# A change to a kernel

A Trainium2 kernel in raw Bass. Each change is traced through the code before it is run; then its result is given, and at the end why.

## The inputs

From the reference program:

~~~python
kernel_name = 'mk_decoder_postln_d1_seqx_r2_cdb7c6'
~~~

The reference program's inputs, by name, type and shape:

~~~text
x: float32 [4, 1024, 512]
ctx_1024: float32 [4, 1024, 512]
L0_attn_wq: float32 [512, 512]
L0_attn_bq: float32 [512]
L0_attn_wk: float32 [512, 512]
L0_attn_bk: float32 [512]
L0_attn_wv: float32 [512, 512]
L0_attn_bv: float32 [512]
L0_attn_wo: float32 [512, 512]
L0_attn_bo: float32 [512]
L0_attn_pw1: float32 [3, 256, 512]
L0_attn_pb1: float32 [3, 256]
L0_attn_pw2: float32 [3, 16, 256]
L0_attn_pb2: float32 [3, 16]
L0_attn_sw1: float32 [256, 512]
L0_attn_sb1: float32 [256]
L0_attn_sw2: float32 [3, 256]
L0_attn_sb2: float32 [3]
L0_xattn_W_Q: float32 [16, 512, 32]
L0_xattn_W_K: float32 [16, 512, 32]
L0_xattn_W_V: float32 [16, 512, 32]
L0_xattn_g_w: float32 [512, 512]
L0_xattn_g_b: float32 [512]
L0_xattn_out_w: float32 [512, 512]
L0_xattn_out_b: float32 [512]
L0_ffn_clip_x: float32 [1]
L0_ffn_clip_down: float32 [1]
L0_ffn_w_gate: float32 [1408, 512]
L0_ffn_w_up: float32 [1408, 512]
L0_ffn_w_down: float32 [512, 1408]
~~~

## The kernel

This version passes the check below. Parts that the changes do not touch are left out, as marked.

~~~python
from contextlib import ExitStack
import numpy as np
import concourse.bass as bass
from concourse import mybir
F32 = mybir.dt.float32
F16 = mybir.dt.float16
BF16 = mybir.dt.bfloat16
ALU = mybir.AluOpType
ACT = mybir.ActivationFunctionType
AXX = mybir.AxisListType.X
P = 128
B, L, D, H, HD = 4, 1024, 512, 16, 32
NT = L // P
I = 1408
IT = I // P
XS = 16.0
WS = 1024.0
US = 1.0 / (XS * WS)
# ... lines 19 to 25 left out
UNITS = [(b, g) for b in range(B) for g in range(4)]
HALVES = [(b, hf) for b in range(B) for hf in range(2)]
# ... lines 28 to 32 left out
    def wait_ge(self, sem, n):
        if n > self.past.get(id(sem), 0):
            self.past[id(sem)] = n
            self.eng.wait_ge(sem, n)
class Slots:
    def __init__(self, n):
        self.n, self.i, self.busy = n, -1, set()
        self.at, self.before, self.now, self.turn = {}, {}, [None] * n, {}
    def take(self, key):
        n = self.n
        assert len(self.busy) < n, key
        self.i = next(j % n for j in range(self.i + 1, self.i + 1 + n) if j % n not in self.busy)
        self.busy.add(self.i)
        self.at[key], self.before[key], self.now[self.i] = self.i, self.now[self.i], key
        self.turn[key] = 1 + sum(1 for k in self.at if self.at[k] == self.i and k != key)
# ... lines 48 to 51 left out
    for it in plan:
# ... lines 53 to 67 left out
class Phase:
    def __init__(self, nc, name):
        self.nc, self.name, self.ctx, self.own = nc, name, ExitStack(), []
    def sem(self, n):
        self.own.append(self.nc.alloc_semaphore(name=f"{self.name}_{n}"))
        return self.own[-1]
    def sems(self, names):
        return [self.sem(n) for n in names.split()]
    def sb(self, n, shape, dt):
        return self.ctx.enter_context(self.nc.sbuf_tensor(f"{self.name}_{n}", shape, dt))
# ... lines 78 to 90 left out
class Flow:
    def __init__(self):
        self.now, self.made, self.later = 0.0, 0, []
        self.order = {e: [] for e in ("SP", "ACT", "DVE", "POOL", "PE")}
        self.free = {e: 0.0 for e in self.order}
# ... lines 96 to 98 left out
    def put(self, engine, item, length, end=None, ok=None, begin=None, tail=0.17):
        self.ready[engine].append((item, length, end, ok, begin, tail))
    def after(self, wait, step):
        self.made += 1
        self.later.append((self.now + wait, self.made, step))
    def start(self, engine, piece):
        item, length, end, _, begin, tail = piece
# ... lines 106 to 108 left out
        self.free[engine] = self.now + length
# ... lines 110 to 143 left out
            self.now, _, step = self.later.pop(0)
            step()
# ... lines 146 to 152 stand in the diff
CAP = {"sc": 3, "max": 4, "qk": 2, "v": 2, "wo": 2, "rv": 2}
RV, RV0, RVSTEP = range(NT), 14.6, 0.22
LATE, FINAL = (B - 1, 1), (B - 1, 0)
def half_ahead(b, qb):
    return (b, 1) if qb == 0 else (b - 1, 0) if b else None
def attention_plan():
    flow = Flow()
    flow.alone = ("splitx", "nwlo")
    put, after = flow.put, flow.after
    bk, ob, pf = Slots(7), Slots(1), Slots(NP)
    stage, on, xt = Slots(2), Slots(2), Slots(4)
    ctx = Slots(4)
    done, adder = set(), {}
    V, S, M, Q, W, R = [], [], [], [], [], []
    held = {}
    def has(*keys):
        return all(k in done for k in keys)
    def room(slots):
        return len(slots.busy) < slots.n
# ... lines 172 to 181 left out
    def pe_item(stream, place, item, length, end, ok=None, begin=None, tail=0.25):
        stream.append((place, (item, length, end, ok, begin, tail)))
    def product(stream, places, kind, key, ok, end):
        work = (kind, *key)
# ... lines 186 to 189 left out
    def qk(u, n, hf, places):
        b, g = UNITS[u]
        key = (b, g, n, hf)
# ... lines 193 to 200 stand in the diff
            give_bank(work)
            for j in range(4):
                put("SP", ("stack", u, n, hf, j), 1.9, lambda j=j: after(1.3, lambda: done.add(("stack", u, n, hf, j))),
# ... lines 204 to 206 left out
        work = ("v", b, t)
# ... lines 208 to 213 left out
    def res(b, qb, k, place):
        key = (b, qb, k)
        def landed():
            put("POOL", ("res", *key), 1.21, lambda: done.add(("res", *key)), lambda: has("bvo"))
# ... lines 218 to 220 left out
    def wo(b, qb, k, places):
        work = ("wo", b, qb, k)
# ... lines 223 to 235 left out
        def scale():
# ... lines 237 to 247 left out
    def maxima(u, j, qt, hf, place):
        n = min(512, (qt + 1) * P - hf * 512)
        work = ("max", u, j, qt, hf)
# ... lines 251 to 263 left out
        pe_item(M, place, work, 0.000458 * n,
                lambda: put("DVE", work, 0.07 + 0.00104 * n + (0.18 if qt // 4 == hf else 0.0), out, lambda: not u or has(("nm2", u - 1))),
                lambda: bank_ok("max") and has(("stack", u, "q", qt // 4, j), ("stack", u, "k", hf, j), "init"),
                lambda: take_bank(work))
    def score(u, qb, j, kt, place):
        key = (u, qb, j, kt)
# ... lines 270 to 276 stand in the diff
                pv(u, qb, kt)
        pe_item(S, place, work, 0.000458 * n + (0.06 if kt >= 4 * qb else 0.0), made,
# ... lines 279 to 295 left out
    def add(u, qb, j, kt):
        key = (u, qb, j, kt)
        n = width(kt, qb)
        if kt == 1:
            load = {e: max(flow.free[e] - flow.now, 0) + sum(p[1] for p in flow.ready[e]) for e in ("POOL", "DVE")}
            adder[key[:3]] = "add.d" if load["POOL"] > load["DVE"] + DVESPARE else "add.p"
        kind = adder[key[:3]]
        def out():
            done.add(("add", *key))
            pf.give(key)
            if kt == 4 * qb + 3 and has(*(("add", u, qb, i, kt) for i in range(4))):
                sums(u, qb)
        put("POOL" if kind == "add.p" else "DVE", (kind, *key), 0.12 + 0.00212 * n if kind == "add.p" else 0.15 + 0.0012 * n, out,
            lambda: kt == 1 or has(("add", u, qb, j, kt - 1)))
    def sums(u, qb):
        work = ("sum", u, qb)
# ... lines 312 to 322 left out
    def loadx(b, k, place):
        key = ("x", b, k)
        def landed():
            put("ACT", ("splitx", b, k), 1.0, lambda: put("DVE", ("splitx", b, k), 1.15, parted),
                lambda: has(("qk", b - 1, 3, "q", 0), ("v", b - 1, NT - 1)))
# ... lines 328 to 335 left out
        key = ("m", b, k)
# ... lines 337 to 344 left out
    def next_weight(n, i, place):
        key = ("nw", n, i)
        def landed():
            if RNAMES[n] == "WV":
                put("DVE", ("nwmean", n, i), 2.5, split)
            else:
                split()
        def split():
# ... lines 353 to 357 left out
    def context(t, place):
        key, work = ("c", t), ("rv", t)
        def landed():
            put("ACT", ("splitc", t), 0.65, lambda: put("DVE", ("splitc", t), 0.75, parted),
                lambda: t < 2 or room(ctx) and has(*(("stack", LAST, n, hf, j) for n in "kq" for hf in range(2) for j in range(4))),
                lambda: t > 1 and ctx.take(key))
# ... lines 364 to 373 left out
    def policy(r):
        def step(i):
            if i == POL:
                return
            item = ("pol", r, i)
            def ended():
# ... lines 380 to 383 left out
            if i in (2, 6):
                put("ACT", item, 1.6, ended)
            elif i in (1, 3, 9):
                def made():
                    put("DVE", item, 0.4, lambda: (give_bank(item), ended()))
# ... lines 389 to 395 stand in the diff
        def made():
# ... lines 397 to 414 stand in the diff
                split(item[1:])
            elif item[0] == "loadw1":
                split(("w1", 0))
                split(("w1", 1))
            elif item[0] == "loadx0":
                k = item[1]
                def lo():
                    done.add(("splitx", 0, k))
                    if k == 3:
                        done.add(("splitx", 0))
# ... lines 425 to 432 stand in the diff
    begin()
    bias()
# ... lines 435 to 441 stand in the diff
        steps = [(qb, j, kt) for qb in (1, 0) for kt in range(4 * qb + 4) for j in range(4)]
        for i, (qb, j, kt) in enumerate(steps):
# ... lines 444 to 462 left out
    Q.sort(key=lambda v: v[0])
# ... lines 464 to 472 left out
        for first in V:
# ... lines 474 to 487 left out
    num = {}
    for e in flow.order:
        for it, n in numbered(flow.order[e]).items():
            assert num.setdefault(it, n) == n or it[0] == "pol", it
    return flow.order, flow.yields, num, adder, dict(bk=bk, ob=ob, pf=pf, stage=stage, on=on, xt=xt, ctx=ctx)
def attention_phase(nc, A, x1d, share, keep, vr, cth, x1_out):
    ph = Phase(nc, "a")
    sb = ph.sb
    order, yields, num, adder, slots = attention_plan()
    bk, ob, pf, stage, on, xt, ctx = (slots[n] for n in ("bk", "ob", "pf", "stage", "on", "xt", "ctx"))
# ... lines 498 to 501 left out
    Wh = {n: sb(f"{n}h", [P, 4, D], F16) for n in ("wv", "wo")}
    Wl = {n: sb(f"{n}l", [P, 4, D], F16) for n in ("wv", "wo")}
    Wh["wq"], Wl["wq"] = halves[8:10]
    Wh["wk"], Wl["wk"] = sb("wkh", [P, 4, D], F16), sb("wkl", [P, 4, D], F16)
    wsum = sb("wsum", [P, 32], F32)
    xmh = sb("xmh", [P, 4, 8], F16)
    sw2, pw2 = sb("sw2", [P, 2, 3], F32), sb("pw2", [P, 6, 16], F32)
    b1 = sb("b1", [P, 8], F32)
# ... lines 510 to 516 stand in the diff
    Qs = [sb(f"Qs{i}", [P, 4, L], F16) for i in range(2)]
    Ks = [sb(f"Ks{i}", [P, 4, L], F16) for i in range(2)]
# ... lines 519 to 521 left out
    Pf = [sb(f"P{i}", [P, 512], F32) for i in range(NP)]
# ... lines 523 to 531 left out
    xtb, late = keep.rows, [Ks[(LAST - 1) % 2][:, j, :].bitcast(F32) for j in range(4)]
    st, ag = sb("st", [P, 4, 6], F32), sb("ag", [P, 4, 2], F32)
    sd, rs, mr = sb("sd", [P, 4], F32), sb("rs", [P, 4], F32), sb("mr", [P, 4], F32)
    xm = sb("xm", [P, 4, 4], F32)
# ... lines 536 to 547 stand in the diff
    w1_in = ph.sems("w1a_in w1b_in")
    x_in, xt_in = ph.sems("x_in0 x_in1"), ph.sems("xt_in0 xt_in1 xt_in2 xt_in3")
    late_in, late_out = ph.sems("late_in0 late_in1 late_in2 late_in3"), ph.sems("late_out0 late_out1 late_out2 late_out3")
# ... lines 551 to 557 stand in the diff
        "w_hi x_hi qk_act oc_act p_exp neg_act o_hi pol_act sd_act nw_hi")
    w_lo, nw_lo, xm_dve, max_dve, nm2_dve, qk_lo, sum_dve, ri_dve, rr_dve, rt_dve, o_dve, wo_dve, bn_dve, ag_dve, rs_dve = ph.sems(
        "w_lo nw_lo xm_dve max_dve nm2_dve qk_lo sum_dve ri_dve rr_dve rt_dve o_dve wo_dve bn_dve ag_dve rs_dve")
    tn_act, pol_dve, cast_dve, init_dve, ws_dve = ph.sems("tn_act pol_dve cast_dve init_dve ws_dve")
    eps_pool, init_pool, add_pool, o_lo, res_pool = ph.sems("eps_pool init_pool add_pool o_lo res_pool")
    add_dve, x_lo, v_act, bvo_mm, bo_dve = ph.sems("add_dve x_lo v_act bvo_mm bo_dve")
# ... lines 564 to 572 stand in the diff
        return late[k] if (b, qb) == LATE else xtb[xt.at[(b, qb, k)]]
    def stage_free(key):
        if key[0] == "m":
            return xm_dve, num[("sumx", *key[1:])]
# ... lines 577 to 581 left out
    def after(key):
        k = bk.before[key]
# ... lines 584 to 590 stand in the diff
    def added(u, qb, j, kt):
        kind = adder[(u, qb, j)]
# ... lines 593 to 602 left out
        prior = pf.before[key]
# ... lines 604 to 607 left out
    def sync(sp):
        w = Passed(sp)
        for it in order["SP"]:
# ... lines 611 to 637 stand in the diff
            elif kind in ("loadx", "loadm"):
                b, k = key
# ... lines 640 to 642 left out
                sp.dma_start(stageb[i][:, :], A["xT"][b, k * P:(k + 1) * P, :]).then_inc(x_in[i], 16)
# ... lines 644 to 655 left out
            elif kind == "stack":
# ... lines 657 to 661 left out
                dst = (Qs if n == "q" else Ks)[u % 2]
# ... lines 663 to 665 left out
            elif kind == "woout":
# ... lines 667 to 669 left out
                sp.dma_start(x1d[r0:r0 + P, :], rows_of(*key)[:, :]).then_inc(
                    late_out[k] if (b, qb) == LATE else x1_out[xt.at[key]], 16)
        for k in range(4):
            w.wait_ge(late_out[k], 16)
    def scalar(act):
# ... lines 675 to 681 stand in the diff
                    w.wait_ge(w1_in[i], 32)
                    act.activation(w1h[:, 2 * i:2 * i + 2, :], w1st[i], ACT.Copy, scale=WS).then_inc(w_hi, 1)
                else:
                    w.wait_ge(w_in[n], 16)
                    act.activation(Wh[n][:, :, :], wst[WST[n]], ACT.Copy, scale=WS).then_inc(w_hi, 1)
# ... lines 687 to 721 left out
            elif kind == "rv":
# ... lines 723 to 725 left out
                act.activation(vr[:, t, :], bank_of(it)[:, :], ACT.Copy, scale=US).then_inc(rv_act, 1)
            elif kind == "pol":
# ... lines 728 to 737 stand in the diff
                    act.activation(lg[0:b1_ - b0, 0:51], le[0:b1_ - b0, 0:51], ACT.Exp).then_inc(pol_act, 1)
            elif kind == "v":
                b, t = key
                w.wait_ge(v_mm, num[it])
                if b == 0:
                    w.wait_ge(x_lo, 4)
                    w.wait_ge(xm_dve, 4)
                elif b == 1:
                    w.wait_ge(w_lo, 6)
                else:
                    w.wait_ge(pv_mm, num[("pv", 4 * (b - 2) + 3, 0, 3)])
                act.activation(V[b % 2][:, t, :], bank_of(it)[:, :], ACT.Copy, scale=US * XS).then_inc(v_act, 1)
            elif kind == "qk":
                b, g, n, hf = key
# ... lines 752 to 762 stand in the diff
                        w.wait_ge(*stacked(u - 1, n, hf, j))
                act.activation(parts[n][0][:, cs], pb[:, :], ACT.Identity, bias=bias, scale=scale)
                act.activation(pb[:, :], pb[:, :], ACT.Identity, bias=bias, scale=scale).then_inc(qk_act, 1)
            elif kind == "maxend":
                u = key[0]
                w.wait_ge(nm_mm, num[it])
                if u:
                    w.wait_ge(neg_in, 16 * u)
                act.activation(nmT[:, :], bank_of(it)[0:32, 0:P], ACT.Copy, scale=-1.0).then_inc(neg_act, 1)
# ... lines 772 to 774 left out
            elif kind == "res":
                b, qb, k = key
                r0 = b * L + (4 * qb + k) * P
                if (b, qb) == LATE:
                    w.wait_ge(max_mm, num[("max", LAST - 1, 3, 7, 0)])
                    w.wait_ge(sc_mm, num[("sc", LAST - 1, 0, 3, 3)])
                    act.dma_start(late[k], A["x"][r0:r0 + P, :]).then_inc(late_in[k], 16)
                else:
# ... lines 783 to 785 left out
                    w.wait_ge(cast_dve, 3)
                    act.dma_start(xtb[i][:, :], A["x"][r0:r0 + P, :]).then_inc(xt_in[i], 16)
# ... lines 788 to 796 stand in the diff
                w.wait_ge(pv_mm, num[("pv", u, qb, 4 * qb + 3)])
                if prior:
# ... lines 799 to 801 left out
            elif kind == "out":
# ... lines 803 to 805 left out
                if b:
                    w.wait_ge(wo_mm, num[("wo", b - 1, qb, 3)])
# ... lines 808 to 820 left out
    def vector(dve):
        w = Passed(dve)
        for it in order["DVE"]:
# ... lines 824 to 839 left out
            elif kind == "sumx":
# ... lines 841 to 843 left out
                    w.wait_ge(x_in[stage.at[("m", b, k)]], 16 * stage.turn[("m", b, k)])
                else:
# ... lines 846 to 855 stand in the diff
                    dve.tensor_copy(d, xtb[i][:, 0:P]).then_inc(cast_dve, 1)
                dve.memset(nm[:, :], -3e38).then_inc(init_dve, 1)
                dve.memset(mqk[:, 0:512 - P], 0.0).then_inc(init_dve, 1)
# ... lines 859 to 864 left out
            elif kind == "nwmean":
                n, i = key
                si = stage.at[("nw", n, i)]
                wv = stageb[si][:, :].rearrange("p (k e) -> p k e", e=HD)
# ... lines 869 to 871 left out
                dve.tensor_reduce(wsum[:, :], wv, AXX, ALU.add).then_inc(ws_dve, 1)
# ... lines 873 to 875 left out
            elif kind == "nwlo":
# ... lines 877 to 880 left out
                dve.scalar_tensor_tensor(lo, stageb[si][:, :].rearrange("p (k o) -> p k o", k=2), WS, hi,
# ... lines 882 to 894 stand in the diff
                elif i == 1:
                    p3 = bank_of(it)[:, 0:64].rearrange("p (c n) -> p c n", n=8)
                    w.wait_ge(pol_mm, 3 * r + 1)
                    dve.scalar_tensor_tensor(hpre[:, :, bs], p3[:, :, 0:n], 1.0 / (L * WS),
                                             b1[:, :].unsqueeze(2).broadcast_to([P, 8, n]), ALU.mult, ALU.add
                                             ).then_inc(pol_dve, 1)
                    w.wait_ge(pol_dve, d0 + 3)
                    dve.scalar_tensor_tensor(hpre[:, :, bs], p3[:, :, n:2 * n], 1.0 / (L * WS), hpre[:, :, bs],
                                             ALU.mult, ALU.add).then_inc(pol_dve, 1)
# ... lines 904 to 928 left out
                elif i == 8:
# ... lines 930 to 932 left out
                    dve.tensor_scalar(len_[:, 0:3], len_[:, 0:3], lmn[:, 0:1], None, ALU.mult).then_inc(pol_dve, 1)
                    w.wait_ge(pol_dve, d0 + 16)
                    dve.tensor_scalar(hgn, lgn[:, 3:19], len_[:, 0:1], None, ALU.mult).then_inc(pol_dve, 1)
                    for p in (1, 2):
                        w.wait_ge(pol_dve, d0 + 16 + p)
                        dve.scalar_tensor_tensor(hgn, lgn[:, 3 + 16 * p:19 + 16 * p], len_[:, p:p + 1], hgn,
                                                 ALU.mult, ALU.add).then_inc(pol_dve, 1)
                    w.wait_ge(pol_dve, d0 + 19)
                    if r:
                        w.wait_ge(pol_mm, 3 * r)
                    dve.tensor_tensor(hgd[0:n, 0:n, :], hgn.unsqueeze(1).broadcast_to([n, n, 16]),
# ... lines 944 to 961 stand in the diff
            elif kind == "qk":
# ... lines 963 to 968 left out
                dve.tensor_tensor(parts[n][1][:, cs], bank_of(it)[:, :], parts[n][0][:, cs], ALU.subtract
                                  ).then_inc(qk_lo, 1)
# ... lines 971 to 977 stand in the diff
                if qt // 4 == hf:
                    w.wait_ge(cast_dve, 3)
                    dve.tensor_tensor_reduce(bank_of(it)[:, 0:n], bank_of(it)[:, 0:n], mqk[:, 512 - n:512], 1.0, -3e38,
                                             ALU.add, ALU.max, nm[:, col:col + 1]).then_inc(max_dve, 1)
                else:
                    dve.tensor_reduce(nm[:, col:col + 1], bank_of(it)[:, 0:n], AXX, ALU.max).then_inc(max_dve, 1)
# ... lines 984 to 989 left out
            elif kind == "add.d":
                u, qb, j, kt = key
                off = max(0, kt * P - qb * 512)
# ... lines 993 to 1037 left out
    def gpsimd(pool):
# ... lines 1039 to 1049 left out
        for it in order["POOL"]:
# ... lines 1051 to 1053 left out
            if kind == "add.p":
                u, qb, j, kt = key
                off = max(0, kt * P - qb * 512)
# ... lines 1057 to 1081 left out
    def tensor(pe):
# ... lines 1083 to 1089 left out
        for it in order["PE"]:
            name, _, part = it[0].partition(".")
            kind, key = it[0], it[1:]
            if name in ("qk", "v", "wo", "rv"):
# ... lines 1094 to 1114 left out
                elif name == "v":
                    b, t = key
                    if part == 0:
                        w.wait_ge(x_lo, 4 * (b + 1))
                        w.wait_ge(w_lo, SPLITW[("wv",)])
                    jobs = [(p[:, k, t * P:(t + 1) * P], q[:, k, :]) for p, q, k in mm3_jobs(xh, xl, Wh["wv"], Wl["wv"])]
                    product(pb[:, :], jobs, part, v_mm)
                else:
                    b, qb, k = key
                    t = 4 * qb + k
                    if part == 0:
                        w.wait_ge(o_lo, num[("out", 4 * b + 3, qb)])
                        w.wait_ge(w_lo, SPLITW[("wo",)])
                    jobs = [(p[:, kk, t * P:(t + 1) * P], q[:, kk, :]) for p, q, kk in mm3_jobs(Oh, Ol, Wh["wo"], Wl["wo"])]
                    product(pb[:, :], jobs, part, wo_mm)
# ... lines 1130 to 1136 stand in the diff
                m.then_inc(bvo_mm, 1)
            elif kind == "pol":
                r, i = key
                b0, b1_ = POLB[r]
                n = b1_ - b0
                if i in (1, 3, 9):
# ... lines 1143 to 1149 stand in the diff
                            for ww, cols in ((w1h, 2 * n), (w1l, n)):
                                m = pe.matmul(pb[:, 8 * c:8 * c + cols], ww[:, k, c * P:(c + 1) * P],
                                              xmh[:, k, 2 * b0:2 * b0 + cols],
                                              start=(c == 0 and k == 0 and ww is w1h), stop=True, skip_group_check=True)
                    m.then_inc(pol_mm, 1)
                elif i == 3:
                    w.wait_ge(pol_act, 2 * r + 1)
                    w.wait_ge(const_in, NCONST)
                    for h2 in range(2):
                        pe.matmul(pb[0:n, 64:67], hid[:, h2, b0:b1_], sw2[:, h2, :], start=(h2 == 0), stop=(h2 == 1))
                    for p in range(3):
                        for h2 in range(2):
                            m = pe.matmul(pb[0:n, 67 + 16 * p:83 + 16 * p], hid[:, 2 + 2 * p + h2, b0:b1_],
# ... lines 1163 to 1169 stand in the diff
                u, j, qt, hf = key
                s, pb, n = u % 2, bank_of(it), min(512, (qt + 1) * P - hf * 512)
# ... lines 1172 to 1176 left out
            elif kind == "maxend":
                w.wait_ge(*after(it))
                w.wait_ge(const_in, NCONST)
                w.wait_ge(nm2_dve, num[it])
                pe.transpose(bank_of(it)[0:32, 0:P], nm2[:, :], identf[:, :]).then_inc(nm_mm, 1)
            elif kind == "sc":
                u, qb, j, kt = key
                s, pb, off = u % 2, bank_of(it), max(0, kt * P - qb * 512)
# ... lines 1185 to 1194 left out
            elif kind == "pv":
                u, qb, kt = key
                b, g = UNITS[u]
                off, o = max(0, kt * P - qb * 512), obank[ob.at[(u, qb)]]
# ... lines 1199 to 1228 left out
    return 3 if key[0] in "md" and key[2] == 2 else 4
# ... lines 1230 to 1233 left out
def retention_plan():
    flow = Flow()
    flow.rank = RANK
    put, after = flow.put, flow.after
# ... lines 1238 to 1240 left out
    done, held = set(), {}
    KV, K0, X, QG, A, R, O, F, E, E1 = [], [], [], [], [], [], [], [], [], []
    loads = []
    CAPS = {"AD": 4, "Q": 2, "G": 2, "K": 2, "V": 2, "out": 2}
    def has(*keys):
        return all(k in done for k in keys)
    def room(slots):
        return len(slots.busy) < slots.n
    def bank_ok(kind, n=1):
        return len(pj.busy) + n <= pj.n and held.get(kind, 0) + n <= CAPS.get(kind, 1)
    def take(key):
        held[key[0]] = held.get(key[0], 0) + 1
        pj.take(key)
# ... lines 1254 to 1256 left out
    def pe_item(stream, place, item, length, end, ok=None, begin=None, tail=0.25):
        stream.append((place, (item, length, end, ok, begin, tail)))
    def product(stream, places, kind, key, ok, end):
        work = (kind, *key)
# ... lines 1261 to 1269 left out
    def ctx(n):
        b, t = divmod(n, NT)
        def landed():
            put("ACT", ("split", b, t), 0.55, lambda: put("DVE", ("split", b, t), 1.0, split),
                lambda: n < 2 or has(("Vmm" if n - 2 >= NT else "Kmm", n - 2)))
        def split():
# ... lines 1276 to 1323 left out
        key = (b, hf, k)
# ... lines 1325 to 1357 left out
        b, hf, g = u
# ... lines 1359 to 1385 left out
    def out_tile(b, hf, k, places):
        key = (b, hf, k)
        def landed():
            put("POOL", ("y", *key), 1.43, lambda: done.add(("y", *key)))
# ... lines 1390 to 1399 left out
        def scale(k0, end):
# ... lines 1401 to 1412 left out
        work = ("out", *key)
# ... lines 1414 to 1417 left out
    def ffn_weight(key, place):
        def landed():
            put("DVE", ("fmax", *key), 0.7, searched)
# ... lines 1421 to 1442 left out
    for i, key in enumerate(FW):
        ffn_weight(key, 0.5 + 0.58 * i)
    for h, (b, hf) in enumerate(HALVES):
# ... lines 1446 to 1454 left out
    def last_rows():
# ... lines 1456 to 1459 left out
        def scale():
# ... lines 1461 to 1464 left out
    loads.sort(key=lambda v: v[0])
# ... lines 1466 to 1468 left out
    def first(t):
# ... lines 1470 to 1488 left out
    num = {}
    for e in ("PE", "DVE", "ACT", "POOL", "SP"):
        for it, n in numbered(flow.order[e]).items():
            assert num.setdefault(it, n) == n, it
    return flow.order, num, pj, fstage, fint
def retention_phase(nc, A, x1d, x2d, amax, share, keep, V, cth, x1_out, x1_end, xlast, xlast_out, wsc, wq):
    ph = Phase(nc, "r")
    sb = ph.sb
    order, num, pj, fstage, fint = retention_plan()
# ... lines 1498 to 1507 left out
    identf, identb = keep.identf, keep.identb
# ... lines 1509 to 1515 left out
    S = sb("S", [P, NT, 4, HD], F32)
# ... lines 1517 to 1522 left out
    sq, sqT, rex, zt = (sb(n, [P, 512], F32) for n in ("sq", "sqT", "rex", "zt"))
# ... lines 1524 to 1539 left out
    constk_in, const_in = ph.sems("constk_in const_in")
# ... lines 1541 to 1555 left out
    NCONSTK, NCONST = 16, 16 * 6
    def after(key):
        k = pj.before[key]
        return (init_pool, 0) if k is None else (emptied[k[0]], num[k])
    def fstage_free(w, key):
        prior = fstage.before[key]
# ... lines 1562 to 1584 left out
        for it in order["SP"]:
# ... lines 1586 to 1648 left out
        for it in order["ACT"]:
# ... lines 1650 to 1754 left out
        for it in order["DVE"]:
# ... lines 1756 to 1913 left out
        for it in order["POOL"]:
# ... lines 1915 to 1964 left out
        for it in order["PE"]:
# ... lines 1966 to 2077 left out
def ffn_plan():
    flow = Flow()
    flow.rank, flow.alone = FRANK, ("cast.d",)
    put, after = flow.put, flow.after
    pj, tr, xq, i8 = Slots(6), Slots(2), Slots(4), Slots(3)
    done, copier, caster = set(), {}, {}
    T, G, N = [], [], []
    loads = []
    def has(*keys):
        return all(k in done for k in keys)
    def room(slots, n=1):
        return len(slots.busy) + n <= slots.n
    def pe_item(stream, place, item, length, end, ok=None, begin=None, tail=0.25):
# ... lines 2091 to 2157 left out
        key = (n, k)
# ... lines 2159 to 2201 left out
        key = ("top", k)
# ... lines 2203 to 2228 left out
    for it in range(IT):
# ... lines 2230 to 2241 left out
        for it in range(IT):
# ... lines 2243 to 2257 left out
        T.sort(key=lambda v: v[0])
# ... lines 2259 to 2267 left out
    num = {}
    for e in flow.order:
        for it, n in numbered(flow.order[e]).items():
# ... lines 2271 to 2273 left out
    ph = Phase(nc, "f")
    sb = ph.sb
    order, yields, num, copier, caster, pj, tr, xq, i8 = ffn_plan()
    identb, identf, ones, sig = keep.identb, keep.identf, keep.ones, keep.sig
# ... lines 2278 to 2292 left out
    gsc, usc = sb("gsc", [P, IT], F32), sb("usc", [P, IT], F32)
# ... lines 2294 to 2345 left out
        kind = copier[src]
        return (copy_act if kind == "copy.a" else copy_dve), num[(kind, src)]
    def after(key):
        k = pj.before[key]
        if k is None:
            return init_pool, 0
        if k[0] == "gate":
            return silu_act, num[("gated", *k[1:])]
        if k[0] == "up":
            return h_dve, num[("gated", *k[1:])]
        if k[0] == "down":
            return r_dve, num[("residual", *k[1:])]
        return (sdr_dve, 1) if k[0] == "sdr" else (top_dve, 4 * k[1] + 3)
# ... lines 2359 to 2369 left out
        for it in order["SP"]:
# ... lines 2371 to 2410 left out
        for it in order["ACT"]:
# ... lines 2412 to 2466 left out
        for it in order["DVE"]:
# ... lines 2468 to 2558 left out
        for it in order["POOL"]:
# ... lines 2560 to 2578 left out
        for it in order["PE"]:
# ... lines 2580 to 2642 left out
        sb = lambda n, shape, dt: ctx.enter_context(nc.sbuf_tensor(n, shape, dt))
        self.lead, self.sig = sb("lead", [P, 2 * L], F32), sb("sig", [P, 2], F32)
        self.identf, self.identb, self.ones = sb("identf", [P, P], F32), sb("identb", [P, P], BF16), sb("ones", [P, P], F32)
# ... lines 2646 to 2648 left out
def build(nc, A, out):
# ... lines 2650 to 2652 left out
    wq = {"gu": nc.dram_tensor("gu_scratch", [IT, P, 8, P], BF16, kind="Internal").ap(),
          "d": nc.dram_tensor("d_scratch", [4, P, IT, P], BF16, kind="Internal").ap()}
# ... lines 2655 to 2666 left out
def constants():
# ... lines 2668 to 2671 left out
    scale = base[None, :].astype(np.float64) ** power[:, None].astype(np.float64)
# ... lines 2673 to 2677 left out
    cq = np.repeat(cos * scale, 2, axis=1).T * up
    sq = np.repeat(sin * scale, 2, axis=1).T * up
# ... lines 2680 to 2683 left out
    hp = np.arange(P) // HD
# ... lines 2685 to 2687 left out
    rows = lambda t: t.reshape(NT, P, -1).transpose(1, 0, 2).reshape(P, -1)
    return {
# ... lines 2690 to 2697 stand in the diff
                               gam[None, :] ** (P - n)[:, None] / QS, gam[hh] ** P], axis=1),
    }
def kernel(**inputs):
# ... lines 2701 to 2724 left out
    A = {}
    feed = {}
    for n, t in arrays.items():
        feed[f"in_{n}"] = t
        A[n] = nc.dram_tensor(f"in_{n}", t.shape, mybir.dt.from_np(t.dtype), kind="ExternalInput").ap()
# ... lines 2730 to 2733 left out
~~~

## The check

Each version is built for the chip and then run in the instruction-level simulator with its race detector on. The run must end, and the outputs must be finite and agree with the reference within bounds. A version can fail by a data race, a semaphore race, a deadlock, NaN or inf, wrong values, a read of memory that it has not written, or a refusal by the build. The simulator fills memory that was never written with NaN and refuses most reads of bytes that still belong to an earlier tile.

## Change 1, to the kernel above

~~~diff
--- before.py
+++ after.py
@@ -146,7 +146,7 @@
 def mm3_jobs(ah, al, bh, bl):
     return [(u, v, k) for k in range(4) for u, v in ((ah, bh), (al, bh), (ah, bl))]
 NP, NPX = 10, 18
-POL = 11
+POL, NPOL = 10, 21
 POLB = [(0, 1), (1, 4)]
 LAST = len(UNITS) - 1
 QSPAN, MSPAN, DVESPARE = 0.7, 0.8, 4.0
@@ -193,8 +193,7 @@
         work = ("qk", *key)
         def made():
             done.add(work)
-            put("ACT", work, 1.18, split, lambda: (not u or has(*(("stack", u - 1, n, hf, j) for j in range(4))))
-                and (n == "k" or has(("pol", 1 if b else 0, 10))))
+            put("ACT", work, 1.18, split, lambda: not u or has(*(("stack", u - 1, n, hf, j) for j in range(4))))
         def split():
             put("DVE", work, 0.62, parted)
         def parted():
@@ -270,7 +269,7 @@
         work, n = ("sc", *key), width(kt, qb)
         def made():
             done.add(work)
-            put("ACT", work, 0.08 + 0.00083 * n, out, lambda: room(pf), lambda: pf.take(key))
+            put("ACT", work, 0.08 + 0.00083 * n, out, lambda: room(pf) and has(("pol", 1 if UNITS[u][0] else 0, 9)), lambda: pf.take(key))
         def out():
             give_bank(work)
             if j == 3:
@@ -389,7 +388,7 @@
                 V.insert(0, (0, (item, {1: 4.0, 3: 0.9, 9: 0.15}[i], made,
                                  lambda: bank_ok("pol") and has(("w1", 1)), lambda: take_bank(item), 0.25)))
             else:
-                put("DVE", item, {0: 0.35, 4: 0.4, 5: 0.3, 7: 0.5, 8: 0.9, 10: 0.5}[i], ended)
+                put("DVE", item, {0: 0.35, 4: 0.4, 5: 0.3, 7: 0.5, 8: 0.9}[i], ended)
         step(0)
     def bias():
         item = ("bvo",)
@@ -397,18 +396,20 @@
             put("DVE", item, 0.65, lambda: (give_bank(item), done.add("bvo")))
         pe_item(W, 0.05, item, 2.9, made, lambda: bank_ok("bvo") and has("init", ("splitw", "wo")), lambda: take_bank(item))
     def begin():
-        for item, at in ([(("loadw", "wk"), 6.3)] + [(("loadx0", k), 8.0 + k) for k in range(4)]
-                         + [(("loadw1",), 15.5), (("loadw", "wv"), 17.0), (("loadw", "wq"), 20.0), (("consts",), 21.0), (("masks",), 23.0)]):
+        for item, at in ([(("loadw", "wk"), 5.7)] + [(("loadx0", k), 7.8 + 1.2 * k) for k in range(4)]
+                         + [(("loadw", "wq"), 14.0), (("loadw", "wv"), 17.0), (("loadw1",), 22.0)]):
             flow.order["SP"].append(item)
             after(at, lambda item=item: landed(item))
-        flow.free["SP"] = 19.0
+        flow.order["ACT"].append(("consts",))
+        after(12.0, lambda: put("DVE", ("init",), 1.8, lambda: done.add("init")))
+        flow.free["SP"] = 11.5
         flow.free["POOL"] = 25.0
         def split(name, last=None):
             n = 2 if name[0] != "w1" else 2
             def lo():
                 done.add(("w1", name[1]) if name[0] == "w1" else ("splitw", name[0]))
-                if name[0] == "wv":
-                    put("SP", ("loadw", "wo"), 0.5, lambda: after(5.5, lambda: landed(("loadw", "wo"))))
+                if name[0] == "wq":
+                    put("SP", ("loadw", "wo"), 0.5, lambda: after(6.5, lambda: landed(("loadw", "wo"))))
             put("ACT", ("splitw", *name), 1.75, lambda: put("DVE", ("splitw", *name), 2.2, lo))
         def landed(item):
             if item[0] == "loadw":
@@ -425,8 +426,6 @@
                         for i in range(4):
                             put("DVE", ("sumx", 0, i), 1.13, lambda i=i: i == 3 and policy(0))
                 put("ACT", ("splitx", 0, k), 0.95, lambda: put("DVE", ("splitx", 0, k), 1.15, lo))
-            elif item[0] == "masks":
-                put("DVE", ("init",), 1.6, lambda: done.add("init"))
     late_half = [(j, qt, 1) for j in range(4) for qt in range(4, 8)]
     early_half = [(j, qt, 0) for j in range(4) for qt in range(8)]
     MAXES = late_half + early_half
@@ -435,7 +434,7 @@
     for u, (b, g) in enumerate(UNITS):
         products = [(n, hf) for hf in (1, 0) for n in "kq"] if u > 1 else [(n, hf) for n in "kq" for hf in (1, 0)]
         for i, (n, hf) in enumerate(products):
-            first = {(0, "k"): -2.0, (1, "k"): -1.8, (0, "q"): -1.8}.get((u, n), u - 2) + QSPAN * i / 4
+            first = (-3.0 if u == 0 else u - 2) + QSPAN * i / 4
             qk(u, n, hf, [first + QSPAN * p / 12 for p in range(3)])
         for i, k in enumerate(MAXES):
             maxima(u, *k, u - 1 + MSPAN * i / 48)
@@ -510,7 +509,6 @@
     b2 = sb("b2", [4, 51], F32)
     bqk = sb("bqk", [P, 8], F32)
     bvT, bo = sb("bvT", [P, 4], F32), sb("bo", [P, D], F32)
-    jmask = sb("jmask", [P, 16], F32)
     identb, identf, ones = keep.identb, keep.identf, keep.ones
     mqk, mkq = sb("mqk", [P, 512], BF16), sb("mkq", [P, P], BF16)
     cv = sb("cv", [P, 2], F32)
@@ -536,12 +534,11 @@
     hpre, hid = sb("hpre", [P, 8, 4], F32), sb("hid", [P, 8, 4], F32)
     lg, le, lm, hg = sb("lg", [4, 64], F32), sb("le", [4, 64], F32), sb("lm", [4, 8], F32), sb("hg", [4, 16], F32)
     hgd = sb("hgd", [4, 4, 16], F32)
-    gsel, gsc = sb("gsel", [P, 4, 16], F32), sb("gsc", [P, 4, 4], F32)
-    qsc, qbi = sb("qsc", [P, 4, 4], F32), sb("qbi", [P, 4, 4], F32)
+    gates, qbi = sb("gates", [P, B, H], F32), sb("qbi", [P, 4], F32)
     bank, obank = ph.banks("mx", 7), ph.banks("o", 1)
     wst = [V[1][:, 0:4, :], V[1][:, 4:8, :]]
     w1st = [flat(t).bitcast(F32).rearrange("p (a b) -> p a b", b=L) for t in (Oh, Ol)]
-    WST = {"wk": 0, "wv": 1, "wq": 0, "wo": 1}
+    WST = {"wk": 0, "wq": 1, "wv": 0, "wo": 1}
     x0st = [V[0][:, 2 * k:2 * k + 2, :].rearrange("p a b -> p (a b)") for k in range(4)]
     cv_dve = ph.sem("cv_dve")
     w_in = {n: ph.sem(f"{n}_in") for n in ("wk", "wq", "wv", "wo")}
@@ -551,7 +548,7 @@
     stack_in = {(s, n, hf, j): ph.sem(f"stack{s}{n}{hf}{j}")
                 for s in range(2) for n in "kq" for hf in range(2) for j in range(4)}
     x0_in = ph.sems("x00_in x01_in x02_in x03_in")
-    const_in, mask_in, neg_in = ph.sems("const_in mask_in neg_in")
+    const_in, mask_in, neg_in, bqk_in = ph.sems("const_in mask_in neg_in bqk_in")
     qk_mm, v_mm, max_mm, nm_mm, sc_mm, pv_mm, sum_mm, wo_mm, pol_mm = ph.sems(
         "qk_mm v_mm max_mm nm_mm sc_mm pv_mm sum_mm wo_mm pol_mm")
     w_hi, x_hi, qk_act, oc_act, p_exp, neg_act, o_hi, pol_act, sd_act, nw_hi = ph.sems(
@@ -564,9 +561,9 @@
     rv_mm, rv_act, c_hi, c_lo = ph.sems("rv_mm rv_act c_hi c_lo")
     SPLITW = {it[1:]: n for it, n in num.items() if it[0] == "splitw"}
     LASTQK = num[("qk", B - 1, 3, "q", 0)]
-    NCONST = 16 * 12
+    NCONST = 16 * 10
     emptied = {"qk": qk_lo, "v": v_act, "max": max_dve, "maxend": neg_act, "sc": p_exp, "sum": o_dve, "wo": wo_dve, "bvo": bo_dve, "rv": rv_act}
-    POL_EMPTIED = {1: 4, 3: 5, 9: 21}
+    POL_EMPTIED = {1: 4, 3: 5, 9: NPOL}
     def bank_of(key):
         return bank[bk.at[key]]
     def rows_of(b, qb, k):
@@ -584,7 +581,7 @@
         if k is None:
             return eps_pool, 0
         if k[0] == "pol":
-            return pol_dve, 24 * k[1] + POL_EMPTIED[k[2]]
+            return pol_dve, NPOL * k[1] + POL_EMPTIED[k[2]]
         return emptied[k[0]], num[k]
     def stacked(u, n, hf, j):
         return stack_in[(u % 2, n, hf, j)], 48 * (u // 2 + 1)
@@ -611,27 +608,16 @@
             kind, key = it[0], it[1:]
             if kind == "loadw":
                 n = key[0]
-                if n == "wq":
+                if n == "wv":
                     w.wait_ge(w_lo, SPLITW[("wk",)])
                 if n == "wo":
-                    w.wait_ge(w_lo, SPLITW[("wv",)])
+                    w.wait_ge(w_lo, SPLITW[("wq",)])
                 sp.dma_start(wst[WST[n]], A[n].rearrange("(k p) o -> p k o", p=P)).then_inc(w_in[n], 16)
             elif kind == "loadw1":
                 for i in range(2):
                     for n, c0, c1 in (("sw1T", 0, 256), ("pw1T", 256, L)):
                         sp.dma_start(w1st[i][:, :, c0:c1], A[n].rearrange("(k p) c -> p k c", p=P)[:, 2 * i:2 * i + 2, :]
                                      ).then_inc(w1_in[i], 16)
-            elif kind == "consts":
-                for dst, src in ((sw2[:, :, :], A["sw2T"].rearrange("(k p) c -> p k c", p=P)),
-                                 (pw2[:, :, :], A["pw2T"].rearrange("(k p) c -> p k c", p=P)),
-                                 (b1[:, :], A["b1"]), (b2[:, :], A["b2"][0, :].partition_broadcast(4)), (bqk[:, :], A["bqk"]),
-                                 (bvT[:, :], A["bvT"]), (bo[:, :], A["bo"].partition_broadcast(P)),
-                                 (cv[:, 0:1], A["clip_x"].partition_broadcast(P)), (cv[:, 1:2], A["clip_down"].partition_broadcast(P)),
-                                 (jmask[:, :], A["c_jmask"]), (identf[:, :], A["c_ident"]), (ones[:, :], A["c_ones"])):
-                    sp.dma_start(dst, src).then_inc(const_in, 16)
-            elif kind == "masks":
-                for i, n in enumerate(("c_ident", "c_mqk", "c_mkq")):
-                    sp.dma_start(xtb[i][:, 0:P], A[n]).then_inc(mask_in, 16)
             elif kind == "loadx0":
                 k = key[0]
                 sp.dma_start(x0st[k], A["xT"][0, k * P:(k + 1) * P, :]).then_inc(x0_in[k], 16)
@@ -675,7 +661,18 @@
         w = Passed(act)
         for it in order["ACT"]:
             kind, key = it[0], it[1:]
-            if kind == "splitw":
+            if kind == "consts":
+                act.dma_start(bqk[:, :], A["bqk"]).then_inc(bqk_in, 16)
+                for i, n in enumerate(("c_ident", "c_mqk", "c_mkq")):
+                    act.dma_start(xtb[i][:, 0:P], A[n]).then_inc(mask_in, 16)
+                for dst, src in ((b1[:, :], A["b1"]), (ones[:, :], A["c_ones"]),
+                                 (sw2[:, :, :], A["sw2T"].rearrange("(k p) c -> p k c", p=P)),
+                                 (pw2[:, :, :], A["pw2T"].rearrange("(k p) c -> p k c", p=P)),
+                                 (b2[:, :], A["b2"][0, :].partition_broadcast(4)), (identf[:, :], A["c_ident"]),
+                                 (cv[:, 0:1], A["clip_x"].partition_broadcast(P)), (cv[:, 1:2], A["clip_down"].partition_broadcast(P)),
+                                 (bvT[:, :], A["bvT"]), (bo[:, :], A["bo"].partition_broadcast(P))):
+                    act.dma_start(dst, src).then_inc(const_in, 16)
+            elif kind == "splitw":
                 n = key[0]
                 if n == "w1":
                     i = key[1]
@@ -728,10 +725,10 @@
                 r, i = key
                 b0, b1_ = POLB[r]
                 if i == 2:
-                    w.wait_ge(pol_dve, 24 * r + 4)
+                    w.wait_ge(pol_dve, NPOL * r + 4)
                     act.activation(hid[:, :, b0:b1_], hpre[:, :, b0:b1_], ACT.Gelu).then_inc(pol_act, 1)
                 elif i == 6:
-                    w.wait_ge(pol_dve, 24 * r + 11)
+                    w.wait_ge(pol_dve, NPOL * r + 11)
                     if r == 0:
                         w.wait_ge(const_in, NCONST)
                         act.activation(cv[:, :], cv[:, :], ACT.Exp, scale=-1.0)
@@ -752,11 +749,11 @@
                 u = 4 * b + g
                 pb, cs = bank_of(it), slice(hf * 512, (hf + 1) * 512)
                 if n == "q":
-                    scale, bias = qsc[:, b, g:g + 1], qbi[:, b, g:g + 1]
-                    w.wait_ge(pol_dve, 24 if b == 0 else 48)
+                    scale, bias = US * HD ** -0.5, qbi[:, g:g + 1]
+                    w.wait_ge(init_dve, 1)
                 else:
                     scale, bias = US, bqk[:, 4 + g:5 + g]
-                    w.wait_ge(const_in, NCONST)
+                    w.wait_ge(bqk_in, 16)
                 w.wait_ge(qk_mm, num[it])
                 if u:
                     for j in range(4):
@@ -788,9 +785,11 @@
             elif kind == "sc":
                 u, qb, j, kt = key
                 pb, off = bank_of(it), max(0, kt * P - qb * 512)
+                b, h = UNITS[u][0], 4 * UNITS[u][1] + j
                 w.wait_ge(sc_mm, num[it])
+                w.wait_ge(pol_dve, NPOL if b == 0 else 2 * NPOL)
                 p_free(w, key)
-                act.activation(Pf[pf.at[key]][:, off:512], pb[:, off:512], ACT.Exp).then_inc(p_exp, 1)
+                act.activation(Pf[pf.at[key]][:, off:512], pb[:, off:512], ACT.Exp, scale=gates[:, b, h:h + 1]).then_inc(p_exp, 1)
             elif kind == "oc":
                 u, qb = key
                 prior = on.before[key]
@@ -846,10 +845,12 @@
                     w.wait_ge(x0_in[k], 16)
                 dve.tensor_reduce(xm[:, b, k:k + 1], x, AXX, ALU.add).then_inc(xm_dve, 1)
             elif kind == "init":
+                w.wait_ge(bqk_in, 16)
+                dve.tensor_scalar(qbi[:, :], bqk[:, 0:4], HD ** -0.5, None, ALU.mult).then_inc(init_dve, 1)
                 w.wait_ge(const_in, NCONST)
                 bvs = bvT[:, :].unsqueeze(2).broadcast_to([P, 4, P])
                 dve.tensor_scalar(bvh, bvs, XS, None, ALU.mult).then_inc(init_dve, 1)
-                w.wait_ge(init_dve, 1)
+                w.wait_ge(init_dve, 2)
                 dve.scalar_tensor_tensor(bvl, bvs, XS, bvh, ALU.mult, ALU.subtract).then_inc(init_dve, 1)
                 w.wait_ge(mask_in, 48)
                 for i, d in enumerate((identb[:, :], mqk[:, 512 - P:512], mkq[:, :])):
@@ -882,13 +883,13 @@
                                          ALU.mult, ALU.subtract).then_inc(nw_lo, 1)
             elif kind == "pol":
                 r, i = key
-                d0, (b0, b1_) = 24 * r, POLB[r]
+                d0, (b0, b1_) = NPOL * r, POLB[r]
                 n, bs = b1_ - b0, slice(b0, b1_)
                 lgn, len_, lmn, hgn = lg[0:n, :], le[0:n, :], lm[0:n, :], hg[0:n, :]
                 if i == 0:
                     hi, lo = xmh[:, :, 2 * b0:2 * b0 + n], xmh[:, :, 2 * b0 + n:2 * b0 + 2 * n]
                     xs = xm[:, bs, :].rearrange("p b k -> p k b")
-                    w.wait_ge(xm_dve, 4 * b1_)
+                    w.wait_ge(xm_dve, max(num[("sumx", b, k)] for b in range(b0, b1_) for k in range(4)))
                     dve.tensor_copy(hi, xs).then_inc(pol_dve, 1)
                     w.wait_ge(pol_dve, d0 + 1)
                     dve.tensor_tensor(lo, xs, hi, ALU.subtract).then_inc(pol_dve, 1)
@@ -944,18 +945,8 @@
                                       identf[0:n, 0:n].unsqueeze(2).broadcast_to([n, n, 16]), ALU.mult).then_inc(pol_dve, 1)
                 elif i == 9:
                     w.wait_ge(pol_mm, 3 * r + 3)
-                    dve.tensor_tensor(gsel[:, 0:n, :], bank_of(it)[:, 128:128 + 16 * n].rearrange("p (b h) -> p b h", h=16),
-                                      jmask[:, :].unsqueeze(1).broadcast_to([P, n, 16]), ALU.mult).then_inc(pol_dve, 1)
-                elif i == 10:
-                    c = HD ** -0.5
-                    w.wait_ge(pol_dve, d0 + 21)
-                    dve.tensor_reduce(gsc[:, bs, :], gsel[:, 0:n, :].rearrange("p b (g j) -> p b g j", g=4), AXX, ALU.add
-                                      ).then_inc(pol_dve, 1)
-                    w.wait_ge(pol_dve, d0 + 22)
-                    dve.tensor_scalar(qsc[:, bs, :], gsc[:, bs, :], US * c, None, ALU.mult).then_inc(pol_dve, 1)
-                    dve.scalar_tensor_tensor(qbi[:, bs, :], gsc[:, bs, :], c,
-                                             bqk[:, 0:4].unsqueeze(1).broadcast_to([P, n, 4]), ALU.mult, ALU.mult
-                                             ).then_inc(pol_dve, 1)
+                    dve.tensor_copy(gates[:, bs, :], bank_of(it)[:, 128:128 + 16 * n].rearrange("p (b h) -> p b h", h=16)
+                                    ).then_inc(pol_dve, 1)
             elif kind == "bvo":
                 w.wait_ge(bvo_mm, 1)
                 dve.scalar_tensor_tensor(bo[:, :], bank_of(it)[:, :], US, bo[:, :], ALU.mult, ALU.add).then_inc(bo_dve, 1)
@@ -971,7 +962,7 @@
             elif kind == "max":
                 u, j, qt, hf = key
                 n, col = min(512, (qt + 1) * P - hf * 512), (j * 8 + qt) * 2 + hf
-                w.wait_ge(init_dve, 4)
+                w.wait_ge(init_dve, 5)
                 if u:
                     w.wait_ge(nm2_dve, u)
                 w.wait_ge(max_mm, num[it])
@@ -1130,7 +1121,7 @@
             elif kind == "bvo":
                 pb = bank_of(it)
                 w.wait_ge(*after(it))
-                w.wait_ge(init_dve, 2)
+                w.wait_ge(init_dve, 3)
                 w.wait_ge(w_lo, SPLITW[("wo",)])
                 for n, (p, q, k) in enumerate(mm3_jobs(bvh, bvl, Wh["wo"], Wl["wo"])):
                     m = pe.matmul(pb[:, :], p[:, k, :], q[:, k, :], start=(n == 0), stop=(n == 11))
@@ -1143,7 +1134,7 @@
                     pb = bank_of(it)
                     w.wait_ge(*after(it))
                 if i == 1:
-                    w.wait_ge(pol_dve, 24 * r + 2)
+                    w.wait_ge(pol_dve, NPOL * r + 2)
                     w.wait_ge(w_lo, SPLITW[("w1", 1)])
                     for c in range(8):
                         for k in range(4):
@@ -1163,7 +1154,7 @@
                                           pw2[:, 2 * p + h2, :], start=(h2 == 0), stop=(h2 == 1))
                     m.then_inc(pol_mm, 1)
                 elif i == 9:
-                    w.wait_ge(pol_dve, 24 * r + 20)
+                    w.wait_ge(pol_dve, NPOL * r + 20)
                     pe.matmul(pb[:, 128:128 + 16 * n], ones[0:n, :], hgd[0:n, 0:n, :].rearrange("a b h -> a (b h)"),
                               start=True, stop=True).then_inc(pol_mm, 1)
             elif kind == "max":
@@ -2690,8 +2681,7 @@
         "c_ident": np.eye(P), "c_ones": np.ones((P, P)),
         "c_mqk": np.where(n[None, :] > n[:, None], neg, 0.0),
         "c_mkq": np.where(n[None, :] < n[:, None], neg, 0.0),
-        "c_jmask": (np.arange(16)[None, :] % 4 == hp[:, None]),
-        "c_cosQ": np.tile(cq, (4, 1)), "c_sinQ": np.tile(sq, (4, 1)),
+                "c_cosQ": np.tile(cq, (4, 1)), "c_sinQ": np.tile(sq, (4, 1)),
         "c_D": dm / (QS * QS),
         "c_qd": (gam[hh][:, :, None] ** n[None, None, :]).reshape(P, 512) / QS,
         "c_k": np.concatenate([rows(np.repeat(cos / scale, 2, axis=1) * up), rows(sin / scale * up),
~~~

### Trace

1. Inventory, in diff order.
- `POL, NPOL = 10, 21` drops policy step 10.
- The `qk` ACT plan item loses its policy condition. The `sc` ACT plan item gains `has(("pol", ..., 9))`.
- `begin`: load order is now wk, x0, wq, wv, w1, then wo. `("consts",)` moves to the front of ACT, `init` is offered at 12.0, and SP is free from 11.5.
- Streams: the `first` places change for units 0 and 1.
- Buffers: `jmask`, `gsel`, `gsc` and `qsc` go. `gates` [P,4,16] comes, and `qbi` becomes [P,4].
- `WST`: wq and wv swap slots. `bqk_in` is new, and `NCONST` is 160.
- SP waits: wv waits for the wk split, wo for the wq split. The constant DMAs move to ACT.
- ACT: the q scale is an immediate, and exp takes `scale=gates[...]`.
- DVE: `init` gains one increment at its front, policy step 9 copies `gates`, and the `sumx` wait is computed. Waits on `init_dve` become 2, 3 and 5.
- `c_jmask` leaves the constants.

2. Is the arithmetic the same? Before, `gsel` kept columns with `h % 4 == p // 32`, so `gsc[p,b,g]` was the gate of head 4g + p//32. It multiplied US·c on q and c·bqk in the bias. Now q is US·c·product + c·bqk, and the gate multiplies inside exp. For unit u=5, (b,g)=(1,1), j=2: h=6. The old form used partition block 2 of g=1, also head 6. The indices agree.

3. The maxima are now of ungated scores. Exp sees gate·(s − max). Softmax ignores the shift, but a negative gate would turn the mask into a huge positive argument. Are gates positive? Columns 0:51 pass through `ACT.Exp`. Heads are columns 3 to 50, and step 8 sums them with `len_` as weights. Part of step 7 is left out. The exponential points to positive gates, though the printed lines do not prove it. The numeric value of `neg` is also left out.

4. Is the scale filled on all partitions? PE multiplies `ones[0:n,:]` by the diagonal `hgd`, giving [128, 16n] at columns 128 on. For r=1, n=3: columns 128 to 175, copied to `gates[:, 1:4, :]`. Every partition holds every gate. A score tile keeps one head, so one [128,1] fp32 SBUF column is right. The Trainium skill's ScalarE page allows per-partition scale pointers with a PSUM input.

5. `pol_dve` counts. Step 0 gives 2 and step 1 gives 4. Step 6 waits for 11. Step 8 ends at 20 (`d0 + 19` awaited before `hgd`), and step 9 gives 21. Round 1 ends at 42. The exp waits `NPOL if b == 0 else 2 * NPOL`: 21 for units 0 to 3, 42 from unit 4. `POL_EMPTIED[9]` is 21 and `after` uses `NPOL * k[1]`. The PE waits are 2 and 20 for r=0, 23 and 41 for r=1. Round 1 writes other bytes of `gates` than units 0 to 3 read, so nothing there is unordered.

6. `init_dve` counts: qbi 1, bvh 2, bvl 3, memset nm 4, memset mqk 5. `w.wait_ge(init_dve, 2)` covers bvh before bvl, PE waits 3 for both, and `max` waits 5. ACT's q waits 1 for qbi. The same-engine read after write that the VectorE page warns about is guarded for bvh.

7. DMA counts. `const_in`: b1, ones, sw2, pw2, b2, identf, two cv, bvT, bo make 10, so 160. `mask_in`: 3 make 48. `bqk_in`: 16. Each wait takes the full total, so partial completions cannot satisfy it. Readers of bqk are the k bias (after `bqk_in`) and qbi (after `bqk_in`).

8. Which waits went with the removed ACT wait on `NCONST`? On DVE, step 1 reads `b1` with no wait of its own. It stands behind `init`, which waits for `const_in`. In the plan `init` is offered at 12.0, while w1 lands at 22.0, so `init` precedes policy step 1. PE step 3 and `maxend` wait on `const_in` themselves, as does ACT step 6 before touching `cv`.

9. Can q's `w.wait_ge(init_dve, 1)` deadlock, since the plan has no such edge? DVE would need `("qk", ..., "q", ...)` ahead of `init`. wq lands at 14.0, then takes ACT 1.75, DVE 2.2 and the product, so the q half arrives after about 18. `init` is ready from 12.0 with 1.8 of work, against four x splits and four `sumx`. The scheduler's ranking is left out, but the margin is several microseconds. The constants DVE needs are issued first on ACT, with no wait before them.

10. Staging slots. Slot 0 holds wk then wv, and slot 1 holds wq then wo. wv waits on `SPLITW[("wk",)]` and wo on `SPLITW[("wq",)]`. `w_lo` comes from DVE's subtraction, which needs the ACT half first, so both readers are done. `V[1]` output waits for `w_lo` 6: wk, wq, wv, wo and two w1. All six are counted.

11. w1 staging lies in `Oh` and `Ol`. Formerly q's wait on the policy stood between its readers and attention output. Now exp waits for `pol_dve` 21, and policy step 1 on PE waits for `SPLITW[("w1", 1)]`. Output follows pv, which follows exp, so the chain survives.

12. `V[0]` holds x of batch 0, and `v` waits for `xm_dve` 4. The `sumx` wait now takes a maximum of numbers, and SP starts its later loads earlier. Could `sumx` of batch 1 be among the first four? Batch 0's sums are offered together when the last x split ends. Even if mixed, the v product waits for the wv split, which lands after 17 and comes later on DVE's in-order queue. The `V[0]` write therefore follows those sums.

13. Plan stalls. A waiting score holds at most 3 of 7 banks. Maxima hold up to 4 and are released by DVE, so policy's product can obtain one. Policy 0 needs only `sumx` and w1, and policy 1 was needed even earlier before this change. `ended` formerly fed the key for step 10, so step 9 is recorded the same way. `pf.take` still happens at the start of exp.

14. Mask staging in `xtb` is issued on ACT, and residual loads into it wait for `cast_dve` 3. Space shrinks. `c_jmask` has no printed reader left. Whether an omitted line names it, or waits on an old `init_dve` count, cannot be seen.

15. Weighing. Counts, slots and algebra close. The remaining doubts are the sign of the gates, `init`'s place on DVE, and aliases of `bvh`/`bvl` now written earlier, whose definitions are left out. The riskiest new access is exp's read of `gates`, closed by `w.wait_ge(pol_dve, NPOL if b == 0 else 2 * NPOL)`. The forecast is a pass.

Verdict before the run: it passes the check (chance of passing: 82 in 100).

### Result

The version passed the check. It also gave the right result on a Trainium2 chip.

## Why change 1 passed

A near version failed with a data race:

~~~text
RaceCondition: Single-core race (core 0)
READ(a_xm) without proper synchronization with prior op WRITE(a_xm) which is DVE instruction #19, but this READ is only synchronized with DVE instructions through #18.
Prior Instruction I-4467 : DVE TensorReduce wait:S[a_x03_in]>=16 out=[dt.float32@a_xm_set+3:[[16, 128], [1, 1]]] in=[dt.float32@vr_set+3072:[[4096, 128], [1, 1024]]] op=AluOpType.add axis=AxisListType.X  update:S[a_xm_dve]++1
Current Instruction I-4479 : DVE TensorCopy wait:S[a_xm_dve]>=4 out=[dt.float16@a_xmh_set:[[32, 128], [8, 4]]] in=[dt.float32@a_xm_set:[[16, 128], [1, 4]]]  update:S[a_pol_dve]++1
Prior Instruction Traceback:
  File 
~~~

From that version to this one:

~~~diff
--- before.py
+++ after.py
@@ -890,5 +890,5 @@
                     hi, lo = xmh[:, :, 2 * b0:2 * b0 + n], xmh[:, :, 2 * b0 + n:2 * b0 + 2 * n]
                     xs = xm[:, bs, :].rearrange("p b k -> p k b")
-                    w.wait_ge(xm_dve, 4 * b1_)
+                    w.wait_ge(xm_dve, max(num[("sumx", b, k)] for b in range(b0, b1_) for k in range(4)))
                     dve.tensor_copy(hi, xs).then_inc(pol_dve, 1)
                     w.wait_ge(pol_dve, d0 + 1)
~~~

The tightest spot is policy step 0, which reads `xm[:, bs, :]`. The change moves the loads (`flow.free["SP"]` from 19.0 to 11.5), so a `sumx` of another batch can likely come among the first four in DVE order. The count 4 then no longer means "batch 0 is summed".

The near version kept `w.wait_ge(xm_dve, 4 * b1_)`, which is 4 for round 0. Its message shows the result: the TensorReduce I-4467, DVE #19, writes `a_xm_set+3`, which is batch 0, k=3. The TensorCopy I-4479 reads four columns from `a_xm_set` after `wait:S[a_xm_dve]>=4`, which covers DVE only through #18.

The passing version waits for `max(num[("sumx", b, k)] ...)` over the round's own batches. That is the number of the last needed sum in whatever order the plan gives, so #19 is covered.

The rule is from the message and the VectorE page: queue order on DVE does not make a same-engine read after write safe. The semaphore must cover the producer.

ACT's `w.wait_ge(xm_dve, 4)` for `v` stayed. It is backed by `v_mm`, since the v product on PE waits for `SPLITW[("wv",)]`; that the wv split stands after the sums on DVE is likely, as the full order is not printed. The new gate read is closed by the `NPOL` wait before exp.

The trace in hindsight. The forecast was right. Steps 5 to 7 close the new counts, and step 12 comes nearest to the real risk. It names the maximum of numbers and asks whether sums of batches mix, but follows only the `V[0]` write. It never says that policy step 0's own read of `xm` needs that maximum, and step 15 ranks the `gates` read first instead. 

Steps 3, 9, 12 and 15 rest partly on left-out lines: the sign of the gates, the scheduler's ranking and the `bvh`/`bvl` aliases. The result settles these for this build and the test's inputs. The near message shows that a fifth `sumx` increment was needed, so the mixing that step 12 left open is real.

To carry over. When a change moves loads or reorders a plan, check each wait whose constant assumes that the first n increments are a particular set, and see that the count is that of the last producer the reader needs, on the same engine too.
